# A change to a kernel

A Trainium2 kernel in raw Bass. Each change is traced through the code before it is run; then its result is given, and at the end why.

## The kernel

This version passes the check below. Parts that the changes do not touch are left out, as marked.

~~~python
import math
from contextlib import ExitStack
import concourse.bass as bass
from concourse import mybir
F32 = mybir.dt.float32
F32R = mybir.dt.float32r
I32 = mybir.dt.int32
ALU = mybir.AluOpType
ACT = mybir.ActivationFunctionType
AX_X = mybir.AxisListType.X
P = 128
T = 2048
D = 256
DH = D // P
NT = T // P
CH = 512
NC = T // CH
TPC = CH // P
# ... lines 19 to 23 left out
FT = F // P
M = 1601
MT = -(-M // P)
MROWS = [min(P, M - m * P) for m in range(MT)]
ITERS = 3
NE = 8
EPS_LN = 1e-5
EPS_RMS = 1e-6
# ... lines 32 to 37 left out
    def __init__(self, eng, sem, base=0):
        self.eng, self.sem, self.n, self.base = eng, sem, 0, base
    def step(self, ins):
        self.n += 1
        ins.then_inc(self.sem, 1)
        self.eng.wait_ge(self.sem, self.base + self.n)
# ... lines 44 to 51 left out
        chain.step(v.scalar_tensor_tensor(out=tmp, in0=y, scalar=-0.5, in1=y, op0=ALU.mult, op1=ALU.mult))
        chain.step(v.tensor_tensor(tmp, tmp, x, ALU.mult))
        chain.step(v.scalar_tensor_tensor(out=y, in0=tmp, scalar=1.5, in1=y, op0=ALU.add, op1=ALU.mult))
# ... lines 55 to 58 left out
def decay_attention_and_mlp(nc, io, shared):
    ident, ones, sT = shared["ident"], shared["ones"], shared["sT"]
    with ExitStack() as ctx:
        def sb(name, shape, dt=F32):
            return ctx.enter_context(nc.sbuf_tensor(name, shape, dt))
        def sem(name):
            shared["head_sems"].append(nc.alloc_semaphore(name))
            return shared["head_sems"][-1]
        bank = [ctx.enter_context(nc.psum_tensor(f"a_bank{i}", [P, CH], F32)) for i in range(8)]
# ... lines 68 to 106 left out
        S = sb("a_S", [P, 4, D])
# ... lines 108 to 124 left out
        up_mm, gelu_ok, g_ok, y_mm, z_ok, res_ok = (sem(f"a_{n}") for n in ("up_mm", "gelu_ok", "g_ok", "y_mm", "z_ok", "res_ok"))
# ... lines 126 to 128 left out
        def chunk(c):
            return slice(c * CH, (c + 1) * CH)
# ... lines 131 to 195 left out
        def _(act):
# ... lines 197 to 215 left out
            act.activation(qw[:], qw[:], ACT.Exp).then_inc(gammas, 1)
            act.activation(lg[:, R:], lg[:, R:], ACT.Exp, scale=float(P)).then_inc(gammas, 1)
            act.wait_ge(ld_x, 16)
            for t in range(NT):
                if t >= 2:
                    act.wait_ge(squares, t - 1)
                act.activation(junk[:, t % 2], x[:, t], ACT.Square, accum_out=ss[:, t:t + 1]).then_inc(squares, 1)
            act.wait_ge(ld_mlp, 32)
            act.activation(w1_hi[:].rearrange("p c f -> p (c f)"), w1_32[:], ACT.Copy).then_inc(hi_w, 1)
            act.activation(w2_hi[:].rearrange("p c f -> p (c f)"), w2_32, ACT.Copy).then_inc(hi_w, 1)
            for t in range(NT + 2):
                if t < NT:
# ... lines 228 to 230 left out
                    act.activation(qkT[:, t % 3], bank[t % 2][0:96, 0:2 * P], ACT.Copy).then_inc(turned_sb, 1)
                if t >= 2:
                    act.wait_ge(o_mm, t - 1)
                    act.activation(oT[:, :, tile(t - 2)], bank[4 + t % 2][:, 0:2 * P].rearrange("p (c t) -> p c t", c=DH),
                                   ACT.Copy).then_inc(o_sb, 1)
            def h2_squares(c):
                for t in range(c * TPC, (c + 1) * TPC):
                    act.wait_ge(h2_sb, t + 1)
                    act.wait_ge(squares, NT + t - 1)
                    act.activation(junk[:, t % 2], h2[:, t], ACT.Square, accum_out=ss[:, t:t + 1]).then_inc(squares, 1)
            def high_part(c):
                for h in range(DH):
                    act.wait_ge(hT_mm, DH * c + h + 1)
                    act.activation(hT_hi[:, h, chunk(c % 3)], bank[2 + (c % 2) * 2 + h][:], ACT.Copy,
                                   scale=cols[:, 2 + h:3 + h]).then_inc(hT_hi_ok, 1)
            def take_x1(c):
                for h in range(DH):
                    act.wait_ge(x1_mm, DH * c + h + 1)
                    act.activation(sT[:, h, chunk(c)], bank[2 + (c % 2) * 2 + h][:], ACT.Copy).then_inc(x1_sb, 1)
# ... lines 250 to 253 left out
            for c in range(NC):
                for f in range(FT):
# ... lines 256 to 259 left out
                    act.activation(g32[:, f % 2], bank[6 + f % 2][:], ACT.Gelu_apprx_tanh,
                                   bias=cols[:, 4 + f:5 + f]).then_inc(gelu_ok, 1)
# ... lines 262 to 274 left out
        def _(v):
# ... lines 276 to 305 left out
            for g in range(2):
# ... lines 307 to 309 left out
                sq = qk_sq[:, ts].rearrange("p t a r -> p (t a) r")
# ... lines 311 to 369 left out
            for c in range(NC):
# ... lines 371 to 379 left out
                for t in range(c * TPC, (c + 1) * TPC):
                    v.wait_ge(y_mm, t + 1)
                    v.wait_ge(res_ok, t + 1)
                    v.tensor_tensor(hn[:, t], bank[t % 2][:, 0:D], hn[:, t], ALU.add).then_inc(z_ok, 1)
                    v.wait_ge(z_ok, t + 1)
# ... lines 385 to 393 left out
        def _(pe):
# ... lines 395 to 474 left out
            for c in range(NC):
                pe.wait_ge(hT_lo_ok, DH * (c + 1))
                for f in range(FT):
# ... lines 478 to 481 left out
                    for h in range(DH):
                        last = three_pass(pe, bank[6 + f % 2][:], w1_hi[:, h, fs], w1_lo[:, h, fs],
                                          hT_hi[:, h, chunk(c % 3)], hT_lo[:, h, chunk(c % 3)], h == 0, h == DH - 1)
# ... lines 485 to 491 left out
                for j in range(TPC):
                    t = c * TPC + j
                    if t >= 2:
                        pe.wait_ge(z_ok, t - 1)
# ... lines 496 to 498 left out
                                          w2_hi[:, f], w2_lo[:, f], f == 0, f == FT - 1)
                    last.then_inc(y_mm, 1)
            turn_x1(NC - 2)
            turn_x1(NC - 1)
def cross_attention(nc, io, shared):
# ... lines 504 to 509 stand in the diff
        psum = ctx.enter_context(nc.psum_tensor("x_psum", [P, 8, CH], F32))
        bank = [psum[:, i] for i in range(8)]
        base = -(-nc.sbuf_base // 32) * 32
        place = [base]
        def sb(name, shape, dt=F32, at=None):
            size = 4 * math.prod(shape[1:])
            if at is None:
                at = place[0]
                place[0] = -(-(at + size) // 32) * 32
            return nc.alloc_sbuf_tensor_at("x_" + name, shape, dt, offset=at)
        def here():
            return place[0]
        kq_hi = sb("kq_hi", [P, DH, M], F32R)
        kq_lo = sb("kq_lo", [P, DH, M], F32R)
        v_hi = sb("v_hi", [P, MT, D], F32R)
        v_lo = sb("v_lo", [P, MT, D], F32R)
        rsb = sb("rsb", [P, T])
        acc = sb("acc", [P, T])
        w1 = shared["w1"] = nc.alloc_sbuf_tensor_at("w1", [P, NE, DH, F], F32, offset=base)
        wi_hi = sb("wi_hi", [P, DH, G], F32R)
        wi_lo = sb("wi_lo", [P, DH, G], F32R)
        wh_hi = sb("wh_hi", [P, DH, G], F32R)
        wh_lo = sb("wh_lo", [P, DH, G], F32R)
        rs16 = sb("rs16", [P, MT])
        bias = sb("bias", [P, 4 * DH])
# ... lines 535 to 550 stand in the diff
        gates = sb("gates", [P, 2, 4, CH], at=E3_at)
        sq = sb("sq", [P, DH, CH], at=E3_at + 4 * 8 * CH)
# ... lines 553 to 558 stand in the diff
            return p[:, U_SLOT[c % 2]:U_SLOT[c % 2] + DH]
        def chunk(c):
# ... lines 561 to 571 stand in the diff
        NS, NP, GH = len(order), MT * NC, NC * DH
        (s_ok, s_hi_ok, s_lo_ok, sq_ok, sum_ok, stat_mm, rs_ok, rs_stored, diag_ok, bc_mm, rsb_last) = (
            sem(n) for n in ("s_ok", "s_hi_ok", "s_lo_ok", "sq_ok", "sum_ok", "stat_mm", "rs_ok", "rs_stored", "diag_ok", "bc_mm", "rsb_last"))
# ... lines 575 to 582 stand in the diff
        dest = dict(kq_hi=kq_hi, kq_lo=kq_lo, v_hi=v_hi, v_lo=v_lo, wi_hi=wi_hi, wi_lo=wi_lo, wh_hi=wh_hi,
                    wh_lo=wh_lo, rs16=rs16, bias=bias)
        def squares(act, v, c, h):
            if v > 0:
                act.wait_ge(s_ok, (v - 1) * GH + c * DH + h + 1)
            if c > 0 and h == 0:
                act.wait_ge(stat_mm, v * NC + c)
            act.activation(sq[:, h], sT[:, h, chunk(c)], ACT.Square).then_inc(sq_ok, 1)
        def slots_hi(act, v, c, h):
            if v > 0:
                act.wait_ge(s_ok, (v - 1) * GH + c * DH + h + 1)
                act.wait_ge(z_mm, (v - 1) * GH + (c + 1) * DH)
            act.activation(s_hi[:, h, chunk(c)], sT[:, h, chunk(c)], ACT.Copy).then_inc(s_hi_ok, 1)
        def slots_lo(vec, v, c, h):
            vec.wait_ge(s_hi_ok, v * GH + c * DH + h + 1)
            vec.tensor_tensor(s_lo[:, h, chunk(c)], sT[:, h, chunk(c)], s_hi[:, h, chunk(c)].bitcast(F32), ALU.subtract).then_inc(s_lo_ok, 1)
        def add_squares(pool, v, c):
# ... lines 600 to 613 stand in the diff
            vec.wait_ge(stat_mm, v * NC + c + 1)
            k.step(vec.tensor_scalar(st[:, 0, tiles], bank[6].rearrange("p (j n) -> p j n", j=TPC)[:, :, 0], 1.0 / D, EPS_RMS, ALU.mult, ALU.add))
            rsqrt_steps(vec, k, st[:, 1, tiles], st[:, 0, tiles], st[:, 2, tiles])
            if c < LAST:
                vec.sem_inc(rs_ok, 1)
            else:
                vec.tensor_tensor(diag[:].rearrange("p (n j) -> p j n", j=TPC), bc(ident[:], 1, TPC), bc(st[:, 1, tiles], 2, P), ALU.mult).then_inc(diag_ok, 1)
        def spread_rs(sp, v, c):
# ... lines 622 to 627 stand in the diff
            rms=rms, spread_rs=spread_rs, vchain=vchain, stat_mm=stat_mm))
        steps0 = dest["steps"]
        nc.clear_and_free_semaphores(shared["head_sems"])
        block = ctx.enter_context(nc.Block())
        @block.scalar
        def _(act):
# ... lines 634 to 640 stand in the diff
                    if c >= 2:
                        act.wait_ge(z_mm, it * GH + DH * (c - 1))
                    act.activation(u_part(p_hi, c), u32[c % 2][:], ACT.Copy).then_inc(u_hi_ok, 1)
# ... lines 644 to 659 stand in the diff
                        if m >= 2:
                            act.wait_ge(upd_mm, it * NP + (m - 2) * KEEP + c + 1)
                        weights_hi(m * KEEP + c, m, c, (m % 2) * KEEP + c)
                for m in range(MT):
                    if m == 0:
                        act.wait_ge(upd_mm, it * NP + (MT - 2) * KEEP + KEEP)
                    if m == 3:
                        act.wait_ge(upd_mm, it * NP + MT * KEEP)
                    if m >= 4:
                        act.wait_ge(upd_mm, it * NP + MT * KEEP + m - 3)
                    act.wait_ge(p32_ok, (it * MT + m) * 2 + 2)
                    weights_hi(MT * KEEP + m, m, LAST, TAIL_SLOTS[m % 4])
                    if m == 2:
                        act.wait_ge(upd_mm, it * NP + (MT - 1) * KEEP + 2)
                        act.wait_ge(acc_ok, (it + 1) * MT * 2)
# ... lines 675 to 680 stand in the diff
                more = it + 1 < ITERS
                for c in range(NC):
                    for h in range(DH):
                        i = it * GH + c * DH + h
                        r, z, arg, new = (gates[:, h, j] for j in range(4))
                        act.wait_ge(r_mm, i + 1)
                        if i - it * GH >= 2:
                            act.wait_ge(s_ok, i - 1)
                        act.activation(r, bank[3], ACT.Sigmoid, bias=bias[:, h:h + 1]).then_inc(r_ok, 1)
# ... lines 690 to 694 left out
                        act.wait_ge(arg_ok, i + 1)
                        act.activation(new, arg, ACT.Tanh, bias=bias[:, 2 * DH + h:2 * DH + h + 1]).then_inc(n_ok, 1)
                        act.wait_ge(z_mm, i + 1)
                        act.activation(z, bank[5], ACT.Sigmoid, bias=bias[:, DH + h:DH + h + 1]).then_inc(z_ok, 1)
# ... lines 699 to 701 left out
        @block.vector
        def _(v):
            k = Chain(v, vchain, steps0)
            for it in range(ITERS):
                def scale_scores(i):
# ... lines 707 to 736 stand in the diff
                    if c < 2:
                        v.wait_ge(U_ok, it * 2 + c + 1)
                    else:
                        v.wait_ge(upd_mm, it * NP + (MT * KEEP if c < LAST else NP))
                    if c == 1:
                        v.wait_ge(p_lo_ok, (it + 1) * NP)
                    src = U[c][:] if c < 2 else psum[:, 6:8] if c == 2 else psum[:, 0:2]
                    v.tensor_tensor(u32[c % 2][:], src, bc(rinvb[:, chunk(c)], 1, DH), ALU.mult).then_inc(mult_ok, 1)
                def updates_lo(c):
# ... lines 746 to 776 stand in the diff
                more = it + 1 < ITERS
                for c in range(NC):
                    for h in range(DH):
                        i = it * GH + c * DH + h
                        r, z, arg, new = (gates[:, h, j] for j in range(4))
                        s = sT[:, h, chunk(c)]
                        if h == 1 and c + 1 < NC:
                            updates_lo(c + 1)
                        if h == 1 and c >= 1 and more:
                            rms(v, k, it + 1, c - 1)
                        v.wait_ge(hn_mm, i + 1)
                        v.wait_ge(r_ok, i + 1)
                        k.step(v.scalar_tensor_tensor(out=arg, in0=bank[2], scalar=bias[:, 3 * DH + h:3 * DH + h + 1], in1=r,
                                                      op0=ALU.add, op1=ALU.mult))
                        v.sem_inc(hr_ok, 1)
# ... lines 792 to 795 left out
                        v.tensor_tensor(arg, arg, bank[4], ALU.add).then_inc(arg_ok, 1)
# ... lines 797 to 800 left out
                        v.wait_ge(z_ok, i + 1)
                        k.step(v.tensor_tensor(s, s, z, ALU.mult))
                        v.tensor_tensor(s, s, new, ALU.add).then_inc(s_ok, 1)
                if more:
                    slots_lo(v, it + 1, LAST, 0)
# ... lines 806 to 814 stand in the diff
                    for c in range(LAST):
                        spread_rs(sp, it + 1, c)
            sp.wait_ge(upd_mm, ITERS * NP)
            sp.wait_ge(row_mm, ITERS)
            for ex in range(NE):
                sp.dma_start(w1[:, ex], io["w1"][ex].rearrange("(c p) f -> p c f", p=P)).then_inc(shared["ld_e"], 16)
# ... lines 821 to 829 stand in the diff
                                pool.wait_ge(row_mm, it)
                            pool.tensor_copy(to, src).then_inc(acc_ok, 1)
                        else:
                            pool.wait_ge(acc_ok, (it * MT + m - 1) * 2 + part + 1)
                            pool.tensor_tensor(to, to, src, ALU.add).then_inc(acc_ok, 1)
                if it + 1 < ITERS:
                    for c in range(LAST):
                        add_squares(pool, it + 1, c)
        @block.tensor
        def _(pe):
            for it in range(ITERS):
                def score(i):
                    m, c = order[i]
                    n = MROWS[m]
                    ks = slice(m * P, m * P + n)
# ... lines 845 to 854 stand in the diff
                                          s_hi[:, h, chunk(c)], s_lo[:, h, chunk(c)], h == 0, h == DH - 1)
                    last.then_inc(score_mm, 1)
                def update(j, m, c, slot):
                    n = MROWS[m]
                    pe.wait_ge(p_lo_ok, it * NP + j + 1)
                    for h in range(DH):
                        b = 2 + DH * c + h if c < KEEP else h
# ... lines 862 to 894 stand in the diff
                    slots = [(wh_hi, wh_lo, s_hi[:, k, chunk(c)], s_lo[:, k, chunk(c)], k) for k in range(DH)]
                    updates = [(wi_hi, wi_lo, u_part(p_hi, c)[:, k], u_part(p_lo, c)[:, k], k) for k in range(DH)]
                    steps = slots * ("s" in parts) + updates * ("u" in parts)
                    for i, (w_hi, w_lo, x_hi, x_lo, k) in enumerate(steps):
                        if "u" in parts and i == len(steps) - DH:
                            pe.wait_ge(u_lo_ok, it * NC + c + 1)
                        last = three_pass(pe, bank[b], w_hi[:, k, cols], w_lo[:, k, cols], x_hi, x_lo,
                                          i == 0, i == len(steps) - 1)
                    last.then_inc(counted, 1)
                for c in range(NC):
# ... lines 905 to 912 stand in the diff
                        if i > 0:
                            pe.wait_ge(r_ok, it * GH + i)
                        gate(3, 0, h, c, "su", r_mm)
                        if c >= 1 and h == 1 and it + 1 < ITERS:
                            square_sums(pe, it + 1, c - 1)
                        if i > 0:
                            pe.wait_ge(arg_ok, it * GH + i)
                        gate(4, 2, h, c, "u", in_mm)
                        if i > 0:
                            pe.wait_ge(z_ok, it * GH + i)
                        gate(5, 1, h, c, "su", z_mm)
            pe.wait_ge(z_ok, ITERS * GH)
            pe.wait_ge(arg_ok, ITERS * GH)
def prepare_context(nc, io, bank, dest, loose, first):
    kq_hi, kq_lo, v_hi, v_lo = (dest[n] for n in ("kq_hi", "kq_lo", "v_hi", "v_lo"))
    wi_hi, wi_lo, wh_hi, wh_lo, rs16, bias = (dest[n] for n in ("wi_hi", "wi_lo", "wh_hi", "wh_lo", "rs16", "bias"))
    G = 3 * D
    LAST = NC - 1
    with ExitStack() as ctx:
        place = [loose + 4 * 14 * CH]
        def sb(name, shape, dt=F32):
            at = place[0]
            place[0] = -(-(at + 4 * math.prod(shape[1:])) // 32) * 32
            return nc.alloc_sbuf_tensor_at("y_" + name, shape, dt, offset=at)
        def sem(name):
            return ctx.enter_context(nc.semaphore("y_" + name))
# ... lines 939 to 949 left out
        assert 4 * DH * M <= 4 * 8 * CH
        ld_w, ld_c, ld_cT, ld_g, zeroed = sem("ld_w"), sem("ld_c"), sem("ld_cT"), sem("ld_g"), sem("zeroed")
        sq_ok, v32_ok, v_hi_ok = sem("squares"), sem("v32_ok"), sem("v_hi_ok")
# ... lines 953 to 958 left out
        keys = [(h, c) for c in range(-(-M // CH)) for h in range(DH)]
        gru = [(h, n0, min(CH, G - n0)) for h in range(DH) for n0 in range(0, G, CH)]
# ... lines 961 to 963 left out
        def _(sp):
# ... lines 965 to 974 left out
            for c in range(LAST):
                first["spread_rs"](sp, 0, c)
        @block.gpsimd
        def _(pool):
            for c in range(LAST):
                first["add_squares"](pool, 0, c)
# ... lines 981 to 986 left out
        def _(act):
            def keys_hi(i):
                h, c = keys[i]
                n = min(CH, M - c * CH)
                act.wait_ge(kq_mm, i + 1)
                act.activation(kq_hi[:, h, c * CH:c * CH + n], bank[KEY_BANKS[i % DEEP]][:, 0:n], ACT.Copy,
                               scale=cols[:, DH + h:DH + h + 1]).then_inc(kq_hi_ok, 1)
            for h in range(DH):
                first["squares"](act, 0, 0, h)
            for c in range(NC):
                for h in range(DH):
                    if (c, h) != (LAST, DH - 1):
# ... lines 999 to 1001 left out
                if c < LAST:
                    keys_hi(c)
                if c + 1 < LAST:
                    for h in range(DH):
                        first["squares"](act, 0, c + 1, h)
                if c == LAST - 1:
                    first["squares"](act, 0, LAST, 0)
            act.wait_ge(ld_c, 32)
            for m in range(MT):
                if m >= 2:
                    act.wait_ge(sq_ok, m - 1)
                act.activation(junk[:, m % 2], cx[:, m], ACT.Square, accum_out=ss[:, m:m + 1]).then_inc(sq_ok, 1)
# ... lines 1014 to 1016 left out
            act.activation(wh_hi[:], whT[:], ACT.Copy).then_inc(wh_hi_ok, 1)
            for g in range(2):
                act.wait_ge(v32_ok, (8, MT)[g])
                act.activation(v_hi[:, VG[g]], cx[:, VG[g]], ACT.Copy).then_inc(v_hi_ok, 1)
            for i, (h, n0, n) in enumerate(gru):
                act.wait_ge(wi_mm, i + 1)
                act.activation(wi_hi[:, h, n0:n0 + n], bank[GRU_BANKS[i]][:, 0:n], ACT.Copy,
                               scale=cols[:, h:h + 1]).then_inc(wi_hi_ok, 1)
        @block.vector
        def _(v):
# ... lines 1027 to 1032 left out
            def keys_lo(i):
                h, c = keys[i]
                n = min(CH, M - c * CH)
                v.wait_ge(kq_hi_ok, i + 1)
                v.scalar_tensor_tensor(out=kq_lo[:, h, c * CH:c * CH + n], in0=bank[KEY_BANKS[i % DEEP]][:, 0:n],
                                       scalar=cols[:, DH + h:DH + h + 1],
                                       in1=kq_hi[:, h, c * CH:c * CH + n].bitcast(F32),
                                       op0=ALU.mult, op1=ALU.subtract).then_inc(kq_lo_ok, 1)
            for c in range(NC):
                for h in range(DH):
                    if (c, h) != (LAST, DH - 1):
# ... lines 1044 to 1047 left out
            v.wait_ge(sq_ok, MT)
# ... lines 1049 to 1115 left out
def route(nc, io, shared):
    ident, ones, sT = shared["ident"], shared["ones"], shared["sT"]
    emap, token_of, row_of, gate = shared["emap"], shared["token_of"], shared["row_of"], shared["gate"]
    w2, b1, b2, ld_e = (shared[n] for n in ("w2", "b1", "b2", "ld_e"))
# ... lines 1120 to 1122 left out
    with ExitStack() as ctx:
        def sb(name, shape, dt=F32):
            return ctx.enter_context(nc.sbuf_tensor("r_" + name, shape, dt))
        def sem(name):
            return ctx.enter_context(nc.semaphore("r_" + name))
        bank = [ctx.enter_context(nc.psum_tensor(f"r_bank{i}", [P, CH], F32)) for i in range(8)]
# ... lines 1129 to 1133 left out
        rw = sb("rw", [P, DH, NE])
# ... lines 1135 to 1141 left out
        earlier, tile_f, lane, row, spare = (sb(n, t.shape) for n, t in (
# ... lines 1143 to 1168 left out
        turn_mm, z_ok, norm_ok, x2_ok, x2T_mm, x2T_ok, lg_mm, sub_ok, exp_ok = (
            sem(n) for n in ("turn_mm", "z_ok", "norm_ok", "x2_ok", "x2T_mm", "x2T_ok", "lg_mm", "sub_ok", "exp_ok"))
# ... lines 1171 to 1174 left out
        def _(sp):
# ... lines 1176 to 1179 left out
            sp.dma_start(rw[:], io["router_w"].rearrange("(c p) e -> p c e", p=P)).then_inc(ld_r, 16)
# ... lines 1181 to 1190 left out
        def _(pool):
# ... lines 1192 to 1198 left out
            pool.iota(row_i[:], pattern=[[T, TOP], [P, NT]], base=1, channel_multiplier=1).then_inc(consts, 1)
            pool.iota(spare_i[:], pattern=[[P, PLACES]], base=TOP * T + 1, channel_multiplier=1).then_inc(consts, 1)
# ... lines 1201 to 1230 left out
        def _(v):
# ... lines 1232 to 1269 left out
            at = 0
            for step in (1, 2, 4, 8):
                k.step(v.tensor_tensor(cum[:, 1 - at, Z:], cum[:, at, Z:], cum[:, at, Z - step:Z + NT - step], ALU.add))
                at = 1 - at
# ... lines 1274 to 1278 left out
            to = 0
            for step in (1, 2, 4):
                k.step(v.tensor_tensor(end[:, 1 - to, Y:], end[:, to, Y:], end[:, to, Y - step:Y + NE - step], ALU.add))
                to = 1 - to
# ... lines 1283 to 1353 left out
def experts(nc, io, shared):
    ident, sT, emap = shared["ident"], shared["sT"], shared["emap"]
    token_of, row_of = shared["token_of"], shared["row_of"]
    w1, w2, b1, b2, ld_e = (shared[n] for n in ("w1", "w2", "b1", "b2", "ld_e"))
    FP = FT // 2
    with ExitStack() as ctx:
        def sb(name, shape, dt=F32):
            return ctx.enter_context(nc.sbuf_tensor("e_" + name, shape, dt))
        def sem(name):
            return ctx.enter_context(nc.semaphore("e_" + name))
        bank = [ctx.enter_context(nc.psum_tensor(f"e_bank{i}", [P, CH], F32)) for i in range(8)]
# ... lines 1365 to 1387 left out
        def _(pool):
# ... lines 1389 to 1406 left out
            def weights(i, first=False):
                ex = pool.value_load(emap[0:1, bass.ds(i, 1)], min_val=0, max_val=NE - 1)
                if not first:
                    pool.wait_ge(y_mm, i * SH)
                for f in range(FP - 1):
                    pool.tensor_copy(w2_hi[:, 2 * f:2 * f + 2], w2[:, bass.ds(ex, 1), 2 * f:2 * f + 2].rearrange("p e c f -> p (e c) f")).then_inc(w2_hi_ok, 1)
# ... lines 1413 to 1436 left out
        def _(act):
            act.wait_ge(ld_e, 16 * (2 * NE + 2))
            def turn(i, slot):
                act.wait_ge(xT_mm, i + 1)
                act.activation(xT_hi[:, slot].rearrange("p c n -> p (c n)"), bank[0][:], ACT.Copy).then_inc(xT_hi_ok, 1)
            def w1_high(i, ex, f):
                cols = slice(f * 2 * P, (f + 1) * 2 * P)
                act.activation(w1_hi[:, :, cols], w1[:, bass.ds(ex, 1), :, cols].rearrange("p e c f -> p (e c) f"), ACT.Copy).then_inc(w1_hi_ok, 1)
            def body(i, slot, n, first=False, last=False):
                ex = act.value_load(emap[0:1, bass.ds(i, 1)], min_val=0, max_val=NE - 1)
# ... lines 1447 to 1450 left out
                act.activation(w2_hi[:, FT - 2:], w2[:, bass.ds(ex, 1), FT - 2:].rearrange("p e c f -> p (e c) f"), ACT.Copy).then_inc(w2_hi_last, 1)
                for f in range(FP):
# ... lines 1453 to 1455 left out
                    for a in range(2):
                        act.activation(g32[f % 2][:, a], bank[1 + f % 2][:, a * SLOTS:(a + 1) * SLOTS], ACT.Gelu,
                                       bias=b1[:, bass.ds(ex * FT + (2 * f + a), 1)]).then_inc(g32_ok, 1)
# ... lines 1459 to 1461 left out
                    act.activation(g_hi[:, 2 * f:2 * f + 2], g32[f % 2], ACT.Copy).then_inc(g_hi_ok, 1)
# ... lines 1463 to 1478 left out
        def _(v):
# ... lines 1480 to 1496 left out
            def body(i, slot, n, warm_up=False, last=False):
                ex = v.value_load(emap[0:1, bass.ds(i, 1)], min_val=0, max_val=NE - 1)
# ... lines 1499 to 1507 left out
                for s in range(SH):
# ... lines 1509 to 1514 left out
                    v.tensor_tensor(y[slot][:, s], bank[3 + s][:, 0:D], b2[:, bass.ds(ex * D, D)], ALU.add).then_inc(y_ok, 1)
# ... lines 1516 to 1565 left out
def combine(nc, io, shared):
    gate, x2, yk, ld_back = shared["gate"], shared["rows_back"], shared["results_back"], shared["ld_back"]
    with ExitStack() as ctx:
        def sb(name, shape, dt=F32):
            return ctx.enter_context(nc.sbuf_tensor("c_" + name, shape, dt))
        def sem(name):
            return ctx.enter_context(nc.semaphore("c_" + name))
# ... lines 1573 to 1577 left out
        def chunk(c):
            return slice(c * TPC, (c + 1) * TPC)
        @block.sync
        def _(sp):
            for c in range(NC):
                for k in range(TOP):
                    results = io["results"][k * T:(k + 1) * T].rearrange("(t p) d -> p t d", p=P)
                    sp.dma_start(yk[:, k, chunk(c)], results[:, chunk(c)]).then_inc(loaded[c], 16)
            out = io["out"].rearrange("(t p) d -> p t d", p=P)
            for c in range(NC):
                sp.wait_ge(out_ok, (c + 1) * TPC)
                sp.dma_start(out[:, chunk(c)], x2[:, chunk(c)]).then_inc(stored, 16)
            sp.wait_ge(stored, 16 * NC)
        @block.scalar
        def _(act):
            def weigh(c):
                act.wait_ge(loaded[c], BEFORE + 16 * TOP)
                for t in range(c * TPC, (c + 1) * TPC):
                    act.activation(yk[:, 0, t], yk[:, 0, t], ACT.Copy, scale=gate[:, 0, t:t + 1]).then_inc(gated, 1)
            weigh(0)
            for c in range(NC):
# ... lines 1599 to 1601 left out
                for t in range(c * TPC, (c + 1) * TPC):
                    act.activation(x2[:, t], x2[:, t], ACT.Identity, bias=nb[:, t:t + 1], scale=rs[:, t:t + 1]).then_inc(out_ok, 1)
# ... lines 1604 to 1622 left out
def program(nc, io):
    with ExitStack() as ctx:
        def sb(name, shape, dt=F32):
            return ctx.enter_context(nc.sbuf_tensor(name, shape, dt))
        shared = {"ident": sb("ident", [P, P]), "ones": sb("ones", [P, P]), "sT": sb("sT", [P, DH, T]), "head_sems": []}
        shared["loaded"] = [ctx.enter_context(nc.semaphore(f"loaded{c}")) for c in range(NC)]
        decay_attention_and_mlp(nc, io, shared)
        shared |= {"ld_e": ctx.enter_context(nc.semaphore("ld_e"))}
# ... lines 1631 to 1635 left out
        shared |= {"emap": sb("emap", [P, TILES], I32), "token_of": sb("token_of", [P, PLACES], I32),
# ... lines 1637 to 1639 left out
                   "ld_back": ctx.enter_context(nc.semaphore("ld_back"))}
# ... lines 1641 to 1643 left out
def kernel(**inputs):
# ... lines 1645 to 1648 left out
    def turned(x):
        return np.ascontiguousarray(x.T)
    def columns(*names):
        return np.ascontiguousarray(np.concatenate([a[n].reshape(-1, P).T for n in names], axis=1))
# ... lines 1653 to 1663 left out
        "x_cols": columns("L0_xattn_input_norm_w", "L0_xattn_slot_norm_w"),
        "gru_cols": columns("L0_xattn_gru_bi", "L0_xattn_gru_bh"),
        "router_w": a["L0_ffn_router_w"], "router_b": a["L0_ffn_router_b"], "expert_bias": a["L0_ffn_expert_bias"],
        "w1": a["L0_ffn_w1"], "w2": a["L0_ffn_w2"], "b1_cols": columns("L0_ffn_b1"), "b2": a["L0_ffn_b2"],
    }
# ... lines 1669 to 1675 stand in the diff
    r = run_bass_kernel_spmd(nc, [{f"in_{k}": v for k, v in send.items()}], core_ids=[0])
    return r.results[0]["out"].reshape(1, T, D)
~~~

## The check

Each version is built for the chip and then run in the instruction-level simulator with its race detector on. The run must end, and the outputs must be finite and agree with the reference within bounds. A version can fail by a data race, a semaphore race, a deadlock, NaN or inf, wrong values, a read of memory that it has not written, or a refusal by the build. The simulator fills memory that was never written with NaN and refuses most reads of bytes that still belong to an earlier tile.

## Change 1, to the kernel above

~~~diff
--- before.py
+++ after.py
@@ -504,6 +504,7 @@
     ident, ones, sT = shared["ident"], shared["ones"], shared["sT"]
     G = 3 * D
     LAST = NC - 1
+    AHEAD = 4
     with ExitStack() as ctx:
         def sem(name):
             return ctx.enter_context(nc.semaphore("x_" + name))
@@ -535,16 +536,16 @@
         s_hi = sb("s_hi", [P, DH, T], F32R)
         s_lo = sb("s_lo", [P, DH, T], F32R)
         st = sb("st", [P, 3, NT])
-        rw = sb("rw", [P, 2, NT])
-        mx = sb("mx", [P, 2, NC + 2])
+        rw = sb("rw", [P, 3, NT])
+        mx = sb("mx", [P, AHEAD, NC + 2])
         inv = sb("inv", [P, MT, 3])
-        rinvb = sb("rinvb", [P, T])
+        rinvb = rsb
         loose = here()
         KEEP = NC - 1
         E3_at = here()
         E3 = sb("E3", [P, MT, CH])
         e_at = here()
-        e = sb("e", [P, 2, KEEP * CH])
+        e = sb("e", [P, AHEAD, KEEP * CH])
         p_hi = sb("p_hi", [P, 2 * KEEP, CH], F32R)
         p_lo = sb("p_lo", [P, 2 * KEEP, CH], F32R)
         shared["x_end"] = here()
@@ -553,6 +554,7 @@
         u32 = [sb("u32_0", [P, DH, CH], at=e_at + 4 * 4 * CH), sb("u32_1", [P, DH, CH], at=E3_at + 4 * 10 * CH)]
         U = [sb(f"U{c}", [P, DH, CH], at=e_at + 4 * 2 * CH * c) for c in range(2)]
         diag = sb("diag", [P, CH], at=E3_at + 4 * 12 * CH)
+        row = sb("row", [1, T], at=e_at + 4 * 6 * CH)
         U_SLOT = (1, 3)
         TAIL_SLOTS = (3, 4, 5, 0)
         def u_part(p, c):
@@ -561,11 +563,13 @@
             return slice(c * CH, (c + 1) * CH)
         def hs(h):
             return slice(h * P, (h + 1) * P)
-        order = [(0, 0), (0, 1), (0, 2), (1, 0), (1, 1), (1, 2), (0, 3), (1, 3)] + [(m, c) for m in range(2, MT) for c in range(NC)]
+        lead = [(0, 0), (0, 1), (0, 2), (1, 0), (1, 1), (1, 2), (2, 0), (2, 1), (2, 2), (0, 3),
+                (3, 0), (1, 3), (3, 1), (2, 3), (3, 2), (3, 3)]
+        order = lead + [(m, c) for m in range(AHEAD, MT) for c in range(NC)]
         place_of = {mc: i for i, mc in enumerate(order)}
-        lead_banks = [0, 1, 7, 2, 3, 4, 5, 0]
+        SUMS_AT, SPREAD_AT = 5, 8
         def score_bank(i):
-            return lead_banks[i] if i < 8 else 1 - i % 2
+            return (0, 1, 7)[i % 3] if i < len(lead) else 1 - i % 2
         def frees(i):
             before = [j for j in range(i) if score_bank(j) == score_bank(i)]
             return before[-1] if before else None
@@ -575,8 +579,8 @@
         rsb_ok = [sem(f"rsb_ok{c}") for c in range(LAST)]
         (score_mm, scaled, neg_ok, exp_ok, inv_ok, p32_ok, p_hi_ok, p_lo_ok, acc_ok, upd_mm) = (
             sem(n) for n in ("score_mm", "scaled", "neg_ok", "exp_ok", "inv_ok", "p32_ok", "p_hi_ok", "p_lo_ok", "acc_ok", "upd_mm"))
-        (U_ok, row_mm, row_ok, rows_stored, mult_ok, u_hi_ok, u_lo_ok) = (
-            sem(n) for n in ("U_ok", "row_mm", "row_ok", "rows_stored", "mult_ok", "u_hi_ok", "u_lo_ok"))
+        (U_ok, row_mm, row_taken, row_stored, row_back, row_ok, rows_stored, mult_ok, u_hi_ok, u_lo_ok) = (
+            sem(n) for n in ("U_ok", "row_mm", "row_taken", "row_stored", "row_back", "row_ok", "rows_stored", "mult_ok", "u_hi_ok", "u_lo_ok"))
         rinv_ok = [sem(f"rinv_ok{c}") for c in range(NC)]
         (hn_mm, r_mm, in_mm, z_mm, r_ok, z_ok, n_ok, hr_ok, arg_ok, vchain) = (
             sem(n) for n in ("hn_mm", "r_mm", "in_mm", "z_mm", "r_ok", "z_ok", "n_ok", "hr_ok", "arg_ok", "vchain"))
@@ -600,14 +604,10 @@
             pool.wait_ge(sq_ok, v * GH + (c + 1) * DH)
             pool.tensor_tensor(sq[:, 0], sq[:, 0], sq[:, 1], ALU.add).then_inc(sum_ok, 1)
         def square_sums(pe, v, c):
-            if c < LAST:
-                pe.wait_ge(sum_ok, v * LAST + c + 1)
-            else:
-                pe.wait_ge(sq_ok, (v + 1) * GH)
+            pe.wait_ge(sum_ok, v * NC + c + 1)
             for j in range(TPC):
-                for h in range(1 if c < LAST else DH):
-                    last = pe.matmul(bank[6][:, j * P:(j + 1) * P], sq[:, h].rearrange("p (n j) -> p j n", j=TPC)[:, j], ones[:],
-                                     start=(h == 0), stop=(h == (0 if c < LAST else DH - 1)))
+                last = pe.matmul(bank[6][:, j * P:(j + 1) * P], sq[:, 0].rearrange("p (n j) -> p j n", j=TPC)[:, j], ones[:],
+                                 start=True, stop=True)
             last.then_inc(stat_mm, 1)
         def rms(vec, k, v, c):
             tiles = slice(c * TPC, (c + 1) * TPC)
@@ -622,6 +622,8 @@
             sp.wait_ge(rs_ok, v * LAST + c + 1)
             sp.dma_start(io["thin_rs"][v, c].rearrange("(p j) -> p j", p=P), st[:, 1, c * TPC:(c + 1) * TPC]).then_inc(rs_stored, 16)
             sp.wait_ge(rs_stored, 16 * (v * LAST + c + 1))
+            if v > 0:
+                sp.wait_ge(mult_ok, (v - 1) * NC + c + 1)
             sp.dma_start(rsb[:, chunk(c)], io["thin_rs"][v, c].partition_broadcast(P)).then_inc(rsb_ok[c], 16)
         prepare_context(nc, io, bank, dest, loose, dict(
             squares=squares, slots_hi=slots_hi, slots_lo=slots_lo, add_squares=add_squares, square_sums=square_sums,
@@ -634,7 +636,7 @@
             for it in range(ITERS):
                 def weights_hi(j, m, c, slot):
                     n = MROWS[m]
-                    src = e[0:n, m % 2, chunk(c)] if c < KEEP else E3[0:n, m]
+                    src = e[0:n, m % AHEAD, chunk(c)] if c < KEEP else E3[0:n, m]
                     act.activation(p_hi[0:n, slot], src, ACT.Copy).then_inc(p_hi_ok, 1)
                 def updates_hi(c):
                     act.wait_ge(mult_ok, it * NC + c + 1)
@@ -644,16 +646,18 @@
                 squares(act, it, LAST, DH - 1)
                 slots_hi(act, it, LAST, DH - 1)
                 act.wait_ge(bc_mm, it + 1)
+                if it > 0:
+                    act.wait_ge(mult_ok, it * NC)
                 act.activation(rsb[:, chunk(LAST)], bank[6], ACT.Copy).then_inc(rsb_last, 1)
                 for m in range(MT):
                     n = MROWS[m]
                     act.wait_ge(neg_ok, it * MT + m + 1)
-                    act.activation(e[0:n, m % 2], e[0:n, m % 2], ACT.Exp, bias=inv[0:n, m, 0:1],
-                                   accum_out=mx[0:n, m % 2, NC:NC + 1]).then_inc(exp_ok, 1)
+                    act.activation(e[0:n, m % AHEAD], e[0:n, m % AHEAD], ACT.Exp, bias=inv[0:n, m, 0:1],
+                                   accum_out=mx[0:n, m % AHEAD, NC:NC + 1]).then_inc(exp_ok, 1)
                     act.activation(E3[0:n, m], E3[0:n, m], ACT.Exp, bias=inv[0:n, m, 0:1],
-                                   accum_out=mx[0:n, m % 2, NC + 1:NC + 2]).then_inc(exp_ok, 1)
+                                   accum_out=mx[0:n, m % AHEAD, NC + 1:NC + 2]).then_inc(exp_ok, 1)
                     act.wait_ge(inv_ok, it * MT + m + 1)
-                    act.activation(e[0:n, m % 2], e[0:n, m % 2], ACT.Copy, scale=inv[0:n, m, 2:3]).then_inc(p32_ok, 1)
+                    act.activation(e[0:n, m % AHEAD], e[0:n, m % AHEAD], ACT.Copy, scale=inv[0:n, m, 2:3]).then_inc(p32_ok, 1)
                     act.activation(E3[0:n, m], E3[0:n, m], ACT.Copy, scale=inv[0:n, m, 2:3]).then_inc(p32_ok, 1)
                     act.wait_ge(p32_ok, (it * MT + m) * 2 + 1)
                     for c in range(KEEP):
@@ -675,6 +679,9 @@
                         act.wait_ge(p_lo_ok, it * NP + MT * KEEP)
                         for c in range(2):
                             act.activation(U[c][:], psum[:, 2 + DH * c:2 + DH * c + DH], ACT.Copy).then_inc(U_ok, 1)
+                    if m == 6:
+                        act.wait_ge(row_mm, it + 1)
+                        act.activation(row[:].rearrange("p (c n) -> p c n", c=NC), psum[0:1, 2:2 + NC], ACT.Copy).then_inc(row_taken, 1)
                 updates_hi(0)
                 act.wait_ge(upd_mm, (it + 1) * NP)
                 act.wait_ge(p_lo_ok, (it + 1) * NP)
@@ -707,30 +714,30 @@
                     m, c = order[i]
                     n = MROWS[m]
                     v.wait_ge(score_mm, it * NS + i + 1)
-                    if m < 2:
+                    if m < AHEAD:
                         if c < LAST:
                             v.wait_ge(rsb_ok[c], 16 * (it + 1))
                         else:
                             v.wait_ge(rsb_last, it + 1)
                     elif c == 0:
-                        v.wait_ge(acc_ok, (it * MT + m - 2) * 2 + 1)
-                        v.wait_ge(p_lo_ok, it * NP + (m - 1) * KEEP)
-                    out = e[0:n, m % 2, chunk(c)] if c < KEEP else E3[0:n, m]
+                        v.wait_ge(acc_ok, (it * MT + m - AHEAD) * 2 + 1)
+                        v.wait_ge(p_lo_ok, it * NP + (m - AHEAD + 1) * KEEP)
+                    out = e[0:n, m % AHEAD, chunk(c)] if c < KEEP else E3[0:n, m]
                     v.tensor_tensor_reduce(out, bank[score_bank(i)][0:n], rsb[0:n, chunk(c)], rs16[0:n, m:m + 1], -3.0e38,
-                                           ALU.mult, ALU.max, mx[0:n, m % 2, c:c + 1]).then_inc(scaled, 1)
+                                           ALU.mult, ALU.max, mx[0:n, m % AHEAD, c:c + 1]).then_inc(scaled, 1)
                 def negated(m):
                     n = MROWS[m]
                     v.wait_ge(scaled, it * NS + place_of[(m, LAST)] + 1)
-                    v.tensor_reduce(inv[0:n, m, 0:1], mx[0:n, m % 2, 0:NC], AX_X, ALU.max, negate=True).then_inc(neg_ok, 1)
+                    v.tensor_reduce(inv[0:n, m, 0:1], mx[0:n, m % AHEAD, 0:NC], AX_X, ALU.max, negate=True).then_inc(neg_ok, 1)
                 def weights_lo(j, m, c, slot):
                     n = MROWS[m]
-                    src = e[0:n, m % 2, chunk(c)] if c < KEEP else E3[0:n, m]
+                    src = e[0:n, m % AHEAD, chunk(c)] if c < KEEP else E3[0:n, m]
                     v.wait_ge(p_hi_ok, it * NP + j + 1)
                     v.tensor_tensor(p_lo[0:n, slot], src, p_hi[0:n, slot].bitcast(F32), ALU.subtract).then_inc(p_lo_ok, 1)
                 def inverse(m):
                     n = MROWS[m]
                     v.wait_ge(exp_ok, (it * MT + m + 1) * 2)
-                    k.step(v.tensor_tensor(inv[0:n, m, 1:2], mx[0:n, m % 2, NC:NC + 1], mx[0:n, m % 2, NC + 1:NC + 2], ALU.add))
+                    k.step(v.tensor_tensor(inv[0:n, m, 1:2], mx[0:n, m % AHEAD, NC:NC + 1], mx[0:n, m % AHEAD, NC + 1:NC + 2], ALU.add))
                     v.reciprocal(inv[0:n, m, 2:3], inv[0:n, m, 1:2]).then_inc(inv_ok, 1)
                 def normed(c):
                     v.wait_ge(rinv_ok[c], 16 * (it + 1))
@@ -746,31 +753,40 @@
                     v.wait_ge(u_hi_ok, it * NC + c + 1)
                     v.tensor_tensor(u_part(p_lo, c), u32[c % 2][:], u_part(p_hi, c).bitcast(F32), ALU.subtract).then_inc(u_lo_ok, 1)
                 slots_lo(v, it, LAST, DH - 1)
-                scale_scores(0)
-                rms(v, k, it, LAST)
-                for i in range(1, 8):
+                def tile_lo(m):
+                    for c in range(KEEP):
+                        weights_lo(m * KEEP + c, m, c, (m % 2) * KEEP + c)
+                for i, (m, c) in enumerate(lead):
+                    if i == SUMS_AT:
+                        rms(v, k, it, LAST)
                     scale_scores(i)
-                negated(0)
-                inverse(0)
-                negated(1)
-                inverse(1)
-                for c in range(KEEP):
-                    weights_lo(c, 0, c, c)
-                for m in range(2, MT):
+                    if c == LAST:
+                        negated(m)
+                    if (m, c) == (1, LAST):
+                        inverse(0)
+                tile_lo(0)
+                for m in range(AHEAD, MT):
                     for c in range(NC):
                         scale_scores(place_of[(m, c)])
+                        if m == AHEAD and c == 0:
+                            inverse(1)
+                        if m > AHEAD + 1 and c == 1:
+                            inverse(m - 2)
                     negated(m)
-                    for c in range(KEEP):
-                        weights_lo((m - 1) * KEEP + c, m - 1, c, ((m - 1) % 2) * KEEP + c)
+                    tile_lo(m - 3 if m < AHEAD + 2 else m - 2)
+                    if m < AHEAD + 2:
+                        inverse(m - 2)
+                    if m == AHEAD + 1:
+                        tile_lo(m - 2)
+                for m in range(MT - 2, MT):
                     inverse(m)
-                for c in range(KEEP):
-                    weights_lo((MT - 1) * KEEP + c, MT - 1, c, ((MT - 1) % 2) * KEEP + c)
+                    tile_lo(m)
                 for m in range(MT):
                     weights_lo(MT * KEEP + m, m, LAST, TAIL_SLOTS[m % 4])
-                    if m == 7:
-                        v.wait_ge(row_mm, it + 1)
-                        k.step(v.tensor_scalar(rw[:, 0], bank[2][:, 0:8 * NT].rearrange("p (t n) -> p t n", t=NT)[:, :, 0], EPS_RMS, None, ALU.add))
-                        v.reciprocal(rw[:, 1], rw[:, 0]).then_inc(row_ok, 1)
+                    if m == MT - 3:
+                        v.wait_ge(row_back, 16 * (it + 1))
+                        k.step(v.tensor_scalar(rw[:, 1], rw[:, 0], EPS_RMS, None, ALU.add))
+                        v.reciprocal(rw[:, 2], rw[:, 1]).then_inc(row_ok, 1)
                 normed(0)
                 updates_lo(0)
                 normed(1)
@@ -806,9 +822,14 @@
         @block.sync
         def _(sp):
             for it in range(ITERS):
+                sp.wait_ge(row_taken, it + 1)
+                sp.dma_start(io["thin_row"][it].unsqueeze(0), row[:]).then_inc(row_stored, 16)
+                sp.wait_ge(row_stored, 16 * (it + 1))
+                sp.dma_start(rw[:, 0], io["thin_row"][it].rearrange("(p t) -> p t", p=P)).then_inc(row_back, 16)
                 sp.wait_ge(row_ok, it + 1)
-                sp.dma_start(io["thin_inv"][it].rearrange("(p t) -> p t", p=P), rw[:, 1]).then_inc(rows_stored, 16)
+                sp.dma_start(io["thin_inv"][it].rearrange("(p t) -> p t", p=P), rw[:, 2]).then_inc(rows_stored, 16)
                 sp.wait_ge(rows_stored, 16 * (it + 1))
+                sp.wait_ge(scaled, (it + 1) * NS)
                 for c in range(NC):
                     sp.dma_start(rinvb[:, chunk(c)], io["thin_inv"][it, chunk(c)].partition_broadcast(P)).then_inc(rinv_ok[c], 16)
                 if it + 1 < ITERS:
@@ -821,9 +842,10 @@
         @block.gpsimd
         def _(pool):
             for it in range(ITERS):
+                add_squares(pool, it, LAST)
                 for m in range(MT):
                     n = MROWS[m]
-                    for part, src, to in ((0, e[0:n, m % 2], acc[0:n, 0:KEEP * CH]), (1, E3[0:n, m], acc[0:n, KEEP * CH:])):
+                    for part, src, to in ((0, e[0:n, m % AHEAD], acc[0:n, 0:KEEP * CH]), (1, E3[0:n, m], acc[0:n, KEEP * CH:])):
                         pool.wait_ge(p32_ok, (it * MT + m) * 2 + part + 1)
                         if m == 0:
                             if it >= 1 and part == 0:
@@ -845,10 +867,8 @@
                     b = score_bank(i)
                     if frees(i) is not None:
                         pe.wait_ge(scaled, it * NS + frees(i) + 1)
-                    elif it >= 1 and b in (0, 1, 7):
+                    elif it >= 1:
                         pe.wait_ge(mult_ok, it * NC)
-                    elif it >= 1:
-                        pe.wait_ge({2: hr_ok, 3: r_ok, 4: arg_ok, 5: z_ok}[b], it * GH)
                     for h in range(DH):
                         pe.wait_ge(s_lo_ok, it * GH + c * DH + h + 1)
                         last = three_pass(pe, bank[b][0:n], kq_hi[:, h, ks], kq_lo[:, h, ks],
@@ -862,33 +882,36 @@
                         last = three_pass(pe, bank[b], v_hi[0:n, m, hs(h)], v_lo[0:n, m, hs(h)],
                                           p_hi[0:n, slot], p_lo[0:n, slot], m == 0, m == MT - 1)
                     last.then_inc(upd_mm, 1)
-                for i in range(3):
+                for i in range(len(lead)):
+                    if i == SUMS_AT:
+                        square_sums(pe, it, LAST)
+                    if i == SPREAD_AT:
+                        pe.wait_ge(diag_ok, it + 1)
+                        pe.matmul(bank[6], ones[:], diag[:], start=True, stop=True).then_inc(bc_mm, 1)
                     score(i)
-                square_sums(pe, it, LAST)
-                score(3)
-                score(4)
-                pe.wait_ge(diag_ok, it + 1)
-                pe.matmul(bank[6], ones[:], diag[:], start=True, stop=True).then_inc(bc_mm, 1)
-                for i in range(5, 8):
-                    score(i)
-                for m in range(2, MT + 2):
+                for m in range(AHEAD, MT + AHEAD):
                     if m < MT:
                         for c in range(NC):
                             score(place_of[(m, c)])
                     for c in range(KEEP):
-                        if m == 2:
-                            pe.wait_ge(scaled, it * NS + (5, 7, 3)[c])
-                            if c == 2:
-                                pe.wait_ge(rsb_last, it + 1)
-                        update((m - 2) * KEEP + c, m - 2, c, ((m - 2) % 2) * KEEP + c)
+                        if m == AHEAD and it >= 1 and c == 0:
+                            pe.wait_ge(hr_ok, it * GH)
+                            pe.wait_ge(r_ok, it * GH)
+                        if m == AHEAD and it >= 1 and c == 1:
+                            pe.wait_ge(arg_ok, it * GH)
+                            pe.wait_ge(z_ok, it * GH)
+                        if m == AHEAD and c == 2:
+                            pe.wait_ge(scaled, it * NS + len(lead))
+                            pe.wait_ge(rsb_last, it + 1)
+                        update((m - AHEAD) * KEEP + c, m - AHEAD, c, ((m - AHEAD) % 2) * KEEP + c)
                 pe.wait_ge(scaled, (it + 1) * NS)
                 for m in range(MT):
                     update(MT * KEEP + m, m, LAST, TAIL_SLOTS[m % 4])
-                    if m == 5:
+                    if m == 2:
                         pe.wait_ge(acc_ok, (it + 1) * MT * 2)
-                        pe.wait_ge(U_ok, it * 2 + 1)
-                        for t in range(NT):
-                            last = pe.matmul(bank[2][:, t * 8:t * 8 + P], acc[:].rearrange("p (n t) -> p t n", t=NT)[:, t], ones[:], start=True, stop=True)
+                        pe.wait_ge(U_ok, (it + 1) * 2)
+                        for c in range(NC):
+                            last = pe.matmul(bank[2 + c], ones[:], acc[:, chunk(c)], start=True, stop=True)
                         last.then_inc(row_mm, 1)
                 def gate(b, e_from, h, c, parts, counted):
                     cols = slice(e_from * D + h * P, e_from * D + (h + 1) * P)
@@ -905,8 +928,7 @@
                     for h in range(DH):
                         i = c * DH + h
                         if i == 0:
-                            pe.wait_ge(U_ok, (it + 1) * 2)
-                            pe.wait_ge(row_ok, it + 1)
+                            pe.wait_ge(row_taken, it + 1)
                         else:
                             pe.wait_ge(hr_ok, it * GH + i)
                         gate(2, 2, h, c, "s", hn_mm)
@@ -1669,7 +1691,7 @@
     nc = bacc.Bacc("TRN2", target_bir_lowering=False, num_devices=1, dynamic_dma_scratch_size=4096)
     io = {k: nc.dram_tensor(f"in_{k}", v.shape, F32, kind="ExternalInput").ap() for k, v in send.items()}
     for name, shape in (("x1", (T, D)), ("x2", (T, D)), ("results", (TOP * T + ROWS, D)),
-                        ("thin_rs", (ITERS, NC, CH)), ("thin_inv", (ITERS, T))):
+                        ("thin_row", (ITERS, T)), ("thin_rs", (ITERS, NC, CH)), ("thin_inv", (ITERS, T))):
         io[name] = nc.dram_tensor(f"scratch_{name}", shape, F32).ap()
     io["out"] = nc.dram_tensor("out", (T, D), F32, kind="ExternalOutput").ap()
     program(nc, io)
~~~

### Trace

1. Hunks in order.
 - AHEAD = 4. `rw` becomes [P,3,NT], `mx` and `e` get 4 slots, and `rinvb = rsb` replaces a separate tensor.
 - `row` [1,T] is laid at e_at + 6 units of 2048 bytes.
 - `lead` has 16 entries; `score_bank` rotates banks 0, 1, 7.
 - New semaphores are row_taken, row_stored and row_back.
 - `square_sums` always reads `sq[:, 0]`, and sum_ok counts NC per iteration.
 - `spread_rs` and the `rsb` LAST copy gain mult_ok waits.
 - Act, vector and pool use m % AHEAD; vector's inverse/tile_lo order changes.
 - Row sums go to banks 2..5, then `row`, then DRAM, then `rw`.
 - The sync queue waits scaled before filling `rinvb`; pool adds the LAST squares; PE's lead and first-update waits change; `thin_row` is added.

2. Space. From base, with 32-byte rounding: kq 2×12832 = 25664, v 2×13312 = 26624, rsb+acc 16384, wi/wh 24576, rs16+bias 96, s_hi/s_lo 32768, st/rw/mx/inv 192+192+96+160 = 640, E3 26624, e 24576, p_hi/p_lo 24576. The sum is 202528. ident, ones and sT add 17408, giving 219936. 224 KiB less the 4096 scratch is 225280, so about 5,200 bytes stay. The printed tensors fit.

3. Lead list and banks. The entries are (0..3)×(0..3), 16 in all, with each (m,3) after its three others, so negated(m)'s scaled wait covers all four maxima. Banks for i = 0..15 are 0,1,7,...,0. i = 16 takes bank 1 with frees = 13, i = 17 takes bank 0 with frees = 15, i = 18 frees 16. Updates with c = 2 write banks 6 and 7: `pe.wait_ge(scaled, it * NS + len(lead))` clears bank 7 and rsb_last clears bank 6. Banks 2..5 for it >= 1 wait on hr_ok, r_ok, arg_ok and z_ok. Each bank has its wait.

4. Is there a cycle between vector, act and PE? In the lead, inverse(0) follows (1,3) and needs exp_ok 2, which needs neg_ok 1, issued at i = 9. At m = 4, scale(4,0) wants acc_ok 1 and p_lo_ok 3, and tile_lo(0) precedes it. Then come inverse(1), tile_lo(1), inverse(2). At m = 5, scale(5,0) wants p_lo_ok 6, met. Then tile_lo(2), inverse(3), tile_lo(3) follow; the last needs act's wait for upd_mm 4..6, which PE issues after score(5,*), already consumed. At m = 12, tile_lo(10) needs update(8), after score(12,*). The finish needs update(9) and update(10), with no scores left before them. No cycle.

5. Slot reuse. m = 4 rewrites e slot 0 after pool's acc_ok and after tile_lo(0), which itself waited for p_hi. mx slot 0 is rewritten after inverse(0), which waits for exp_ok and for its own step. These hold.

6. LAST squares. Pool's add_squares(it, LAST) waits sq_ok (it+1)*GH, and PE waits sum_ok it*4+4. In v = 0 pool contributes 3 in prepare_context and then 1. Act's squares for chunk LAST were issued after the s_ok that follows vector's read of bank 6 for chunk 2, so bank 6 is free. PE reaches i = 8 and waits diag_ok, which vector issues before scale_scores(5). The counts agree.

7. Row path. PE at tail m = 2 waits all acc_ok and both U_ok. Act gives U_ok at its own m = 2 after weights_hi, so PE is not waiting on something behind itself. Banks 2..5 are then overwritten, and act at m = 6 waits row_mm and copies psum[0:1, 2:6] to `row`, units 6..9 of e (slots 2 and 3). Their readers finished: p_lo_ok MT*KEEP was waited at m = 2, and row_mm implies acc_ok. The store and reload wait row_stored; rw[p,t] = row[16p+t] matches the thin_inv layout. Vector waits row_back at m = 10. PE's gates wait row_taken. This closes.

8. `rinvb = rsb` inside the loop. Scores read rsb until scaled (it+1)*NS, and the sync queue waits that before the four loads. normed(c) reads and increments mult_ok; the next spread_rs waits (v-1)*NC+c+1, and act waits mult_ok it*NC for LAST. Ordered for it = 0 to 1 and 1 to 2.

9. What happens to rsb after the last iteration? The sync queue at it = 2 issues the four rinvb loads with rinv_ok increments and does not wait for them, skips spread_rs, and then runs `sp.wait_ge(upd_mm, ITERS * NP)`, `sp.wait_ge(row_mm, ITERS)` and the eight `sp.dma_start(w1[:, ex], ...)`. `w1` sits at `offset=base`, under the tensors declared before it: kq 0..25664, v to 52288, rsb 52288..60480, acc 60480..68672.

10. Does w1 reach rsb? Its size is 8*2*F*4 = 64F bytes, and the line defining F is left out. Two printed facts bear on it. The w1 loads wait for row_mm, whose only matching reader is `acc`, at 60480 and above. w1 is also declared exactly after acc and before wi_hi, which the gates still read. F = 1024 gives 65536 bytes, under 68672 and covering all rsb. Experts 6 (49152..57344) and 7 (57344..65536) land on it. F = 512 would end w1 at byte 32768, short of `acc`, which the row_mm matmuls read.

11. Does any wait order those loads after normed? upd_mm 3*NP and row_mm 3 both come from PE before the gates. normed(0) only needs U_ok and rinv_ok[0], and normed(2), normed(3) run later, among the gates. No mult_ok or rinv_ok wait stands on the sync queue at it = 2. The Trainium skill's DMA page says two DMAs through one queue are not ordered and that only the completion semaphore orders them. So the expert loads are unordered both with the rinvb loads and with vector's reads of `rinvb[:, chunk(c)]`. Before the change rinvb lay beyond wi/wh, outside w1; rsb itself was dead by then because upd_mm implies all scores were scaled.

12. Weighing. The schedule, banks and row path close. The alias of rinvb onto memory that w1 takes over is left open on every schedule, given the F that the row_mm wait implies. A race report would come before any wrong comparison. The forecast is a data race on rsb's bytes in the last iteration; the remaining doubt is the hidden value of F.

Verdict before the run: it fails with a data race (chance of passing: 12 in 100).

### Result

The version failed with a data race.

~~~text
RaceCondition: Single-core race (core 0)
WRITE(w1_2635) without proper synchronization with prior op READ(x_rsb_2633) which is DVE instruction #1285, but this WRITE is only synchronized with DVE instructions through #1284. The current op is SDMA packets on HWDGE queue of SP (qSPDynamicHW) engines 0,1,2,3,4,5,6,7,8,9,10,11,12,13,14,15 (#62 on engine 0).
Prior Instruction I-5460 : DVE TensorTensor wait:S[x_U_ok]>=5 out=[dt.float32@x_u32_0_2654_set:[[1024, 128], [1, 1024]]] in=[dt.float32@x_U0_2656_set:[[1024, 128], [1, 1024]], dt.float32@x_rsb_2633_set:[[2048, 128], [0, 2], [1, 512]]] op=AluOpType.mult  update:S[x_mult_ok]++1
Current Instruction I-5667 :  SP DMACopy out=[dt.float32@w1_2635_set+12288:[[16384, 128], [1024, 2], [1, 1024]]] in=[dt.float32@in_w1_set+1572864:[[1024, 128], [131072, 2], [1, 1024]]] queue=qSPDynamicHW mode=Copy oob_is_err=True cce_op=AluOpType.bypass single_packet=False ant_dge_precooked=True  update:S[ld_e]+=16
Prior Instruction Traceback:
  File
~~~

## Trying a fix

Steps 9 to 11 found it. The message's WRITE at w1 element 12288 is expert 6, from byte 49152, with F = 1024. The READ, waiting for U_ok 5, is normed(0) at it = 2. The sync queue needs mult_ok ITERS * NC, which also covers the rinvb loads.

~~~diff
--- before.py
+++ after.py
@@ -838,4 +838,5 @@
             sp.wait_ge(upd_mm, ITERS * NP)
             sp.wait_ge(row_mm, ITERS)
+            sp.wait_ge(mult_ok, ITERS * NC)
             for ex in range(NE):
                 sp.dma_start(w1[:, ex], io["w1"][ex].rearrange("(c p) f -> p c f", p=P)).then_inc(shared["ld_e"], 16)
~~~

mult_ok reaches 3 * 4 = 12 only after the four last normed reads, each behind its rinv_ok wait, so both the reads and the loads of rinvb precede every w1 write. The printed gates wait for nothing the expert loads supply, so no cycle appears. No space or count changes. Iterations 0 and 1 already ran without a report; what remains is a fault hidden in the last gates or in later phases, or wrong values. Chance of passing: 88 in 100.

The patched version passed the check.

The run confirms that `sp.wait_ge(mult_ok, ITERS * NC)` removes the reported race and hangs nothing; the patched version was not run on a chip. The patch cures the fault and keeps the alias, but orders more than needed. Experts 0 to 5 end at byte 49152, below `rsb` at 52288, so their loads need not wait for the last `normed` calls. The wait could stand inside the loop, before expert 6; that version was not run. The try's count of four `normed` calls in an iteration rests in part on left-out lines, where `normed(2)` and `normed(3)` are called.

## Why change 1 failed

The rule comes from the code's layout and the Trainium skill's DMA page: a load that takes over bytes must be ordered, by its own wait or through other waits or explicit drains, after the last engine use of those bytes and after any earlier DMA that writes them. Before the change, `rinvb` lay outside `w1`, and `upd_mm` implied that `rsb` was no longer read.

A chip has the same unordered overwrite of the inverses. Whether the timing would expose it was not run.

The trace in hindsight. The forecast was right. Steps 9 to 11 decided it and hold: the alias, `w1` at `offset=base`, and no `mult_ok` wait before the expert loads.

Step 10 inferred the left-out F from the `row_mm` wait, and the message's partition step of 16384 floats settles it at 1024. Step 11's "run later, among the gates" for `normed(2)` and `normed(3)` rests on left-out lines. The unordered write against the `rinvb` loads, also named there, is not in the message. In the patched version the `mult_ok` wait covers it too, because each `normed` waits for its `rinv_ok`.

Two side remarks of the trace are inexact. Step 6 rests bank 6 on an `s_ok` wait, but `squares` has that wait only under `if v > 0`, so the reason does not cover iteration 0. Step 7 says that the store and the reload wait for `row_stored`, but the store waits for `row_taken` and only the reload waits for `row_stored`. Neither bears on the race.

To carry over. When a change aliases a new value onto a buffer that was dead early, list every later tensor placed over those bytes, and check that its load is ordered after the new value's last write and last read, and not only after the old value's.
